# A change to a kernel

A Trainium2 kernel in raw Bass. Each change is traced through the code before it is run; then its result is given, and at the end why.

## The kernel

This version passes the check below. Parts that the changes do not touch are left out, as marked.

~~~python
from contextlib import ExitStack
import concourse.bass as bass
from concourse import mybir
P = 128
F32 = mybir.dt.float32
FR = mybir.dt.float32r
F16 = mybir.dt.float16
BF16 = mybir.dt.bfloat16
I32 = mybir.dt.int32
ALU = mybir.AluOpType
ACT = mybir.ActivationFunctionType
AX_X = mybir.AxisListType.X
H = 16
DH = 16
G = 4
EPS = 1e-5
MASK_BIG = float(2**19)
MAX_SCALE = 16.0
SCORE_ROWS = 112
MAX_ROW = SCORE_ROWS
MAX_SCALE_TWICE = 33632256.0
BLOCK_BIG = 1e30
def need(eng, sem, value, least):
    if least > 0:
        eng.wait_ge(sem, value)
def in_register(eng, value):
    return value if isinstance(value, int) else eng.to_reg(value)
def held(eng, value, most):
    return value if isinstance(value, int) else eng.snap(eng.to_reg(value), donate=True, min_val=0, max_val=most)
def settle(eng, sem, value):
    eng.wait_ge(sem, value)
def stage_steps(n_steps, offsets):
    last = max(offsets) + n_steps
    ramp = max(offsets) + 2
    cuts = sorted({o + n_steps for o in offsets} | {last})
    ranges = [(t, t + 1) for t in range(ramp)]
    at = ramp
    for c in cuts:
        if c - at < 4:
            ranges += [(t, t + 1) for t in range(at, c)]
        elif c > at:
            ranges += [(at, at + 1)] * ((c - at) % 2) + [(at + (c - at) % 2, c)]
        at = max(at, c)
    return ranges
def attention_phase(nc, layer, x_sb, ident_sb, stack, ins, scratch, scratch_w, B, S, D):
    NT = B * S // P
    TB = S // P
    KT = D // P
    EXP_TILES = [(0, 1), (2,), (3,)]
    VW = 2 * DH + 1
    OFF = dict(LD=0, LN=1, PR=5, VP=8, SM=10, MR=11, PV=12, TL=13, OT=16, OP=17)
    RANGES = stage_steps(NT, list(OFF.values()))
    def active(name, t0):
        return OFF[name] <= t0 < OFF[name] + NT
    with ExitStack() as ctx:
        ctx.enter_context(nc.cleanup_on_exit())
        def sb(name, shape, dt):
            return ctx.enter_context(nc.sbuf_tensor(f"L{layer}a_{name}", shape, dt))
        def sem(name):
            return nc.alloc_semaphore(name=f"L{layer}a_{name}")
        src = sb("src", [P, 2 * 2 * 2 * KT, S], FR)
        wqk = src[:, 0:4 * KT * P * 2 // S, :]
        wv = sb("wv", [P, 2, KT, D], FR)
        wo = sb("wo", [P, 2, KT, D], FR)
        wqk_now = sb("wqk_now", [P, 2 * KT, P], FR)
        vsrc = sb("vsrc", [P, 2 * KT, P], FR)
        osrc = sb("osrc", [P, D], F32)
        probs = sb("probs", [P, 2, TB, S], F32)
        plo = sb("plo", [P, 2, TB, S], F16)
        v16 = sb("v16", [P, 2 * TB * H, VW], F16)
        o_sb = sb("o_sb", [P, 2 * TB, D], F32)
        o_raw = sb("o_raw", [P, 2, TB, VW], F32)
        o_sum = sb("o_sum", [P, 2, TB, DH], F32)
        o_rec = sb("o_rec", [P, 2, TB], F32)
        oT = sb("oT", [P, 2, KT, P], FR)
        q32 = sb("q32", [P, S], F32)
        qhl = sb("qhl", [P, 2, S], F16)
        v32 = sb("v32", [P, D], F32)
        craw = sb("craw", [P, 2, KT, P], F32)
        xn = sb("xn", [P, D], F32)
        stat = sb("stat", [P, 6], F32)
        mv = sb("mv", [P, 2], F32)
        rstd = sb("rstd", [P, 2], F32)
        half = sb("half", [P, 1], F32)
        maskT, keep = None, None
        if layer == 0:
            maskT = sb("maskT", [P, TB, S], BF16)
            keep = o_sb[:, :, :].bitcast(BF16).rearrange("p a d -> p (a d)").rearrange("p (a s) -> p a s", s=S)[:, 0:TB, :]
            mraw = plo[:, :, :, :].rearrange("p a b s -> p (a b s)").bitcast(I32).rearrange("p (a s) -> p a s", a=TB)
            kept = sb("kept", [P, 1], F32)
            kept_all = sb("kept_all", [1, 1], I32)
            onesb = sb("onesb", [P, P], BF16)
            onesf = sb("onesf", [P, P], F32)
        nmax = sb("nmax", [P, 2, G * TB], BF16)
        mrow = sb("mrow", [G * TB, P], F16)
        identb = sb("identb", [P, P], BF16)
        bqk = sb("bqk", [P, 4], F32)
        bv_b = sb("bv_b", [P, D], F32)
        bo_b = sb("bo_b", [P, D], F32)
        rowany = sb("rowany", [P, 2, S], BF16)
        ps_t = ctx.enter_context(nc.psum_tensor(f"L{layer}a_ps_t", [P, 2, S], F32))
        ps_u = ctx.enter_context(nc.psum_tensor(f"L{layer}a_ps_u", [P, S], F32))
        ps_s = [ctx.enter_context(nc.psum_tensor(f"L{layer}a_ps_s{c}", [P, S], F32)) for c in range(2)]
        ps_o = ctx.enter_context(nc.psum_tensor(f"L{layer}a_ps_o", [P, 512], F32))
        ps_m = ctx.enter_context(nc.psum_tensor(f"L{layer}a_ps_m", [P, 512], F32))
        ps_n = ctx.enter_context(nc.psum_tensor(f"L{layer}a_ps_n", [P, 512], F32))
        w_in = sem("w_in")
        w_st = sem("w_st")
        w_hi, w_lo = sem("w_hi"), sem("w_lo")
        x_in, c_in = sem("x_in"), sem("c_in")
        bn, mvd, var1, rsd, xnd = sem("bn"), sem("mvd"), sem("var1"), sem("rsd"), sem("xnd")
        xt, xhi, xlo = sem("xt"), sem("xhi"), sem("xlo")
        chi, clo = sem("chi"), sem("clo")
        xb = sem("xb")
        wnow, vnow, onow = sem("wnow"), sem("vnow"), sem("onow")
        prj, q32d, qhi, qlo = sem("prj"), sem("q32d"), sem("qhi"), sem("qlo")
        scr_w, stk = sem("scr_w"), sem("stk")
        vprj, v32d, vhi, vlo = sem("vprj"), sem("v32d"), sem("vhi"), sem("vlo")
        scq, smax = sem("scq"), sem("smax")
        mtr, mev, mdm = sem("mtr"), sem("mev"), sem("mdm")
# ... lines 121 to 125 left out
        N_LOADS = 11 if layer == 0 else 10
        G_SETUP = 9 if layer == 0 else 4
        V_SETUP = 10 if layer == 0 else 1
        wraw = probs[:, :, :, :].rearrange("p a b s -> p (a b s)")
        wraw_qk = wraw[:, 0:4 * KT * P].rearrange("p (m k c) -> p m k c", m=4, k=KT)
        wraw_v = wraw[:, 1024:1024 + KT * D].rearrange("p (k c) -> p k c", k=KT)
        wraw_o = wraw[:, 1536:1536 + KT * D].rearrange("p (k c) -> p k c", k=KT)
        wqk_v = wqk.rearrange("p a s -> p (a s)").rearrange("p (m h k c) -> p m h k c", m=4, h=2, k=KT)
        ctxT = ins["ctxT"].rearrange("(k p) t -> p k t", p=P)
        scr = scratch.rearrange("a h (j d) s -> (a h) d j s", d=DH)
        scr_out = scratch.rearrange("a h p s -> a p h s")
        USES = dict(m=["OP", "PR", "OT"], n=["MR", "VP", "LN"])
        def users(bank, t0):
            return [u for u in USES[bank] if active(u, t0)]
        read_out = dict(MR=mev, PR=q32d, VP=v32d, LN=xlo, OT=olo, OP=xout)
        def steps(eng, body):
            for t0, t1 in RANGES:
                if t1 - t0 == 1:
                    body(t0, t0)
                else:
                    with eng.Fori(t0, t1 - 1, 2) as t:
                        body(t, t0)
                        body(t + 1, t0 + 1)
        def parity(i):
            return (i // TB) % 2
        def batch_end(i):
            return TB * (i // TB) + TB
        def prior_batch(i):
            return TB * ((i - TB) // TB)
        block = ctx.enter_context(nc.Block())
        @block.sync
        def _(sp):
            if layer == 0:
                sp.dma_start(mraw, ins["maskT"].rearrange("(k p) q -> p k q", p=P)).then_inc(w_in, 16)
            for m in range(4):
                w = ins["wqT" if m % 2 == 0 else "wkT"].rearrange("(k p) c -> p k c", p=P)
                sp.dma_start(wraw_qk[:, m], w[:, :, (m // 2) * P:(m // 2 + 1) * P]).then_inc(w_in, 16)
            sp.dma_start(wraw_v, ins["wvT"].rearrange("(k p) c -> p k c", p=P)).then_inc(w_in, 16)
            sp.dma_start(wraw_o, ins["woT"].rearrange("(k p) c -> p k c", p=P)).then_inc(w_in, 16)
            sp.dma_start(bqk[:, 0:4:2], ins["bq"].rearrange("(m p) -> p m", p=P),
                         allow_slow_non_contiguous=True).then_inc(w_in, 16)
            sp.dma_start(bqk[:, 1:4:2], ins["bk"].rearrange("(m p) -> p m", p=P),
                         allow_slow_non_contiguous=True).then_inc(w_in, 16)
            sp.dma_start(bv_b[:, :], ins["bv"].partition_broadcast(P)).then_inc(w_in, 16)
            sp.dma_start(bo_b[:, :], ins["bo"].partition_broadcast(P)).then_inc(w_in, 16)
            sp.wait_ge(w_hi, 1)
            sp.wait_ge(w_lo, 1)
            sp.dma_start(scratch_w.rearrange("m p c -> p m c"), wqk_v.rearrange("p m h k c -> p m (h k c)").bitcast(F32)).then_inc(w_st, 16)
            sp.wait_ge(w_st, 16)
            def body(t, t0):
                i, j = t - OFF["PR"], t0 - OFF["PR"]
                if active("PR", t0):
                    before = in_register(sp, i)
                    settle(sp, w_st, 16)
                    need(sp, prj, before, j)
                    sp.dma_start(wqk_now[:, :, :].rearrange("p a c -> p (a c)").bitcast(F32),
                                 scratch_w[bass.ds(i % 4, 1)].rearrange("m p c -> (m p) c")).then_inc(wnow, 16)
                i, j = t - OFF["VP"], t0 - OFF["VP"]
                if active("VP", t0):
                    before, upto = in_register(sp, i), in_register(sp, i + 1)
                    settle(sp, w_st, 16)
                    need(sp, vprj, before, j)
                    sp.wait_ge(chi, upto)
                    sp.wait_ge(clo, upto)
                    sp.dma_start(vsrc[:, :, :].bitcast(F32), src[:, bass.ds(parity(i) * 8 + 4, 2 * KT), bass.ds((i % TB) * P, P)].bitcast(F32)).then_inc(vnow, 16)
                i, j = t - OFF["LD"], t0 - OFF["LD"]
                if active("LD", t0):
                    need(sp, clo, i - 1, j - 1)
                    need(sp, c_in, 16 * i, 16 * j)
                    if layer == 0:
                        need(sp, x_in, 16 * i, 16 * j)
                        sp.dma_start(x_sb[:, bass.ds(i, 1), :], ins["x"][:, bass.ds(i, 1), :]).then_inc(x_in, 16)
                    sp.dma_start(craw[:, bass.ds(i % 2, 1)], ctxT[:, :, bass.ds(i * P, P)]).then_inc(c_in, 16)
                i, j = t - OFF["MR"], t0 - OFF["MR"]
                if active("MR", t0):
                    sp.wait_ge(mev, i + 1)
                    heads = parity(i) * 32 + ((i % 4) // 2) * 16 + (i % 2) * G
                    sp.dma_start(
                        stack[MAX_ROW:MAX_ROW + 1, bass.ds(heads, G), :].rearrange("o h (t q) -> o (h t) q", q=P),
                        mrow[:, :]).then_inc(mdm, 16)
                i, j = t - OFF["OT"], t0 - OFF["OT"]
                if active("OT", t0):
                    need(sp, otr, i, j)
                    sp.wait_ge(onm, G * batch_end(i))
                    sp.dma_start(osrc[:, :], o_sb[:, bass.ds(parity(i) * TB + i % TB, 1), :].rearrange("p a d -> p (a d)")).then_inc(onow, 16)
                i, j = t - OFF["PR"], t0 - OFF["PR"]
                if active("PR", t0):
                    stacked, upto = in_register(sp, 48 * i), in_register(sp, i + 1)
                    settle(sp, w_st, 16)
                    need(sp, stk, stacked, 48 * j)
                    sp.wait_ge(qhi, upto)
                    sp.wait_ge(qlo, upto)
                    sp.dma_start(scr_out[bass.ds(i % 2, 1)].rearrange("a p h s -> (a p) h s"), qhl[:, :, :]).then_inc(scr_w, 16)
                    scored = in_register(sp, 12 * (4 * ((i - 8) // 4) + 2 * ((i % 4) // 2) + 2))
                    written = in_register(sp, 16 * (i + 1))
                    settle(sp, w_st, 16)
                    need(sp, sck, scored, 12 * (4 * ((j - 8) // 4) + 2 * ((j % 4) // 2) + 2))
                    sp.wait_ge(scr_w, written)
                    dst = bass.ds((i % 8) * 8, 8)
                    is_k = i % 2
                    for r, half_no in enumerate([0, is_k, 1 - is_k]):
                        sp.dma_start(stack[r * DH:(r + 1) * DH, dst, :],
                                     scr[bass.ds(2 * (i % 2) + half_no, 1)].rearrange("a d j s -> (a d) j s")).then_inc(stk, 16)
            steps(sp, body)
            sp.wait_ge(scr_w, 16 * NT)
            sp.wait_ge(stk, 48 * NT)
        @block.tensor
        def _(pe):
            def split3(out, lhs, rhs, n):
                pairs = [(a, b, k) for a, b in ((0, 0), (0, 1), (1, 0)) for k in range(n)]
                for m, (a, b, k) in enumerate(pairs):
                    last = pe.matmul(out, lhs(a, k), rhs(b, k), start=(m == 0), stop=(m == len(pairs) - 1))
                return last
            def build(masked):
                def one_score(out, rows, a, b, at, mask_parts):
                    last = pe.matmul(out, stack[0:rows, bass.ds(a, 1), at * P:(at + 1) * P].rearrange("p a s -> p (a s)"),
                                     stack[0:rows, bass.ds(b, 1), :].rearrange("p a s -> p (a s)"),
                                     start=True, stop=not masked)
                    if masked:
                        for m, (o, lhs, rhs) in enumerate(mask_parts):
                            last = pe.matmul(o, lhs, rhs, start=False, stop=(m == len(mask_parts) - 1))
                    return last
                def first_q_head(i):
                    return held(pe, parity(i) * 32 + ((i % 4) // 2) * 16 + (i % 2) * G, 2 * 32 - 8 - G)
                def scores_q(t, t0, hh, tiles, head):
                    i, j = t - OFF["SM"], t0 - OFF["SM"]
                    if not active("SM", t0):
                        return
                    if hh == 0 and tiles[0] == 0:
# ... lines 255 to 262 left out
                def scores_k(t, t0, hh, c, head):
                    i, j = t - OFF["PV"], t0 - OFF["PV"]
                    if not active("PV", t0):
                        return
                    if hh == 0 and c == 0:
# ... lines 268 to 276 left out
                def times_v(i, j, hh):
                    m, m0 = G * i + hh, G * j + hh
                    pe.wait_ge(plo_v, m + 1)
                    pe.wait_ge(plo_g, m + 1)
                    need(pe, oev, m, m0)
                    if hh == 0:
                        pe.wait_ge(vhi, batch_end(i))
                        pe.wait_ge(vlo, batch_end(i))
                    hi = probs[:, hh % 2, :, :].bitcast(BF16)
                    for qt in range(TB):
                        for kt in range(TB):
                            for part in range(2):
                                if part == 0:
                                    lhs = hi[:, kt, 2 * qt * P + 1:2 * (qt + 1) * P:2]
                                else:
                                    lhs = plo[:, hh % 2, kt, qt * P:(qt + 1) * P]
                                v_at = parity(i) * TB * H + kt * H + (i % 4) * G + hh
                                last = pe.matmul(ps_o[:, qt * VW:(qt + 1) * VW], lhs,
                                                 v16[:, bass.ds(v_at, 1), :].rearrange("p a w -> p (a w)"),
                                                 start=(kt == 0 and part == 0), stop=(kt == TB - 1 and part == 1))
                    last.then_inc(pv, 1)
                def shared(name, t, t0):
                    bank = "m" if name in USES["m"] else "n"
                    at = users(bank, t0).index(name)
                    if at > 0:
                        before = users(bank, t0)[at - 1]
                        pe.wait_ge(read_out[before], t - OFF[before] + 1)
                        return
                    earlier = [r for r in RANGES if r[1] <= t0 and users(bank, r[0])]
                    if earlier and (t0, t0 + 1) not in [(r[0] + 1, r[0] + 2) for r in RANGES if r[1] > r[0] + 1]:
                        before = users(bank, earlier[-1][0])[-1]
                        pe.wait_ge(read_out[before], earlier[-1][1] - OFF[before])
                    if not isinstance(t, int):
                        before = users(bank, t0)[-1]
                        if t0 > OFF[before]:
                            pe.wait_ge(read_out[before], t - OFF[before])
                def max_rows(t, t0):
                    if active("MR", t0):
                        i = t - OFF["MR"]
                        pe.wait_ge(smax, 16 * (i + 1))
                        shared("MR", t, t0)
                        pe.matmul(ps_n[0:G * TB, 0:P], nmax[:, bass.ds(i % 2, 1), :].rearrange("p a c -> p (a c)"),
                                  identb[:, :], start=True, stop=True).then_inc(mtr, 1)
                def project(t, t0):
                    if active("PR", t0):
                        i = t - OFF["PR"]
                        for s in (xhi, xlo, chi, clo):
                            pe.wait_ge(s, batch_end(i))
                        pe.wait_ge(wnow, 16 * (i + 1))
                        shared("PR", t, t0)
                        base = parity(i) * 8 + (i % 2) * 4
                        split3(ps_m[:, :], lambda a, k: wqk_now[:, a * KT + k, :],
                               lambda b, k: src[:, bass.ds(base + b * KT + k, 1), :].rearrange("p a s -> p (a s)"), KT).then_inc(prj, 1)
                def project_v(t, t0):
                    if active("VP", t0):
                        i = t - OFF["VP"]
                        pe.wait_ge(vnow, 16 * (i + 1))
                        shared("VP", t, t0)
                        split3(ps_n[:, 0:D], lambda a, k: vsrc[:, a * KT + k, :], lambda b, k: wv[:, b, k, :], KT).then_inc(vprj, 1)
                def turn_x(t, t0):
                    if active("LN", t0):
                        i = t - OFF["LN"]
                        pe.wait_ge(xnd, i + 1)
                        shared("LN", t, t0)
                        for k in range(KT):
                            last = pe.transpose(ps_n[:, k * P:(k + 1) * P], xn[:, k * P:(k + 1) * P], ident_sb[:, :])
                        last.then_inc(xt, 1)
                def turn_o(t, t0):
                    if active("OT", t0):
                        i = t - OFF["OT"]
                        pe.wait_ge(onow, 16 * (i + 1))
                        shared("OT", t, t0)
                        for k in range(KT):
                            last = pe.transpose(ps_m[:, k * P:(k + 1) * P], osrc[:, k * P:(k + 1) * P], ident_sb[:, :])
                        last.then_inc(otr, 1)
                def project_o(t, t0):
                    if active("OP", t0):
                        i = t - OFF["OP"]
                        pe.wait_ge(ohi, i + 1)
                        pe.wait_ge(olo, i + 1)
                        shared("OP", t, t0)
                        split3(ps_m[:, 0:D], lambda a, k: oT[:, a, k, :], lambda b, k: wo[:, b, k, :], KT).then_inc(oprj, 1)
                def body(t, t0):
                    head_q = first_q_head(t - OFF["SM"]) if active("SM", t0) else None
                    head_k = first_q_head(t - OFF["PV"]) if active("PV", t0) else None
                    for hh in range(G):
                        scores_k(t, t0, hh, 0, head_k)
                        scores_q(t, t0, hh, (0, 1), head_q)
                        if hh == 0:
                            project_o(t, t0)
                        if hh == 2:
                            project_v(t, t0)
                        if hh == 3:
                            turn_o(t, t0)
                            turn_x(t, t0)
                        scores_k(t, t0, hh, 1, head_k)
                        scores_q(t, t0, hh, (2, 3), head_q)
                        scores_k(t, t0, hh, 2, head_k)
                        if hh == 0:
                            max_rows(t, t0)
                        if hh == 1:
                            project(t, t0)
                        if hh > 0 and active("PV", t0):
                            times_v(t - OFF["PV"], t0 - OFF["PV"], hh - 1)
                        if hh == 0 and active("TL", t0):
                            times_v(t - OFF["TL"], t0 - OFF["TL"], G - 1)
                return body
            if layer == 0:
                pe.wait_ge(setup_v, 1)
                pe.wait_ge(setup_g, 5)
                for kt in range(TB):
                    last = pe.matmul(ps_m[:, :], onesb[:, :], keep[:, kt, :], start=(kt == 0), stop=(kt == TB - 1))
                last.then_inc(setup_p, 1)
                pe.wait_ge(setup_v, 2)
# ... lines 391 to 402 left out
        def _(act):
            act.wait_ge(w_in, N_LOADS * 16)
            act.copy(wqk_v[:, :, 0], wraw_qk).then_inc(w_hi, 1)
            act.copy(wv[:, 0], wraw_v).then_inc(w_hi, 1)
            act.copy(wo[:, 0], wraw_o).then_inc(w_hi, 1)
            act.wait_ge(w_lo, 3)
            act.wait_ge(w_st, 16)
            def exponentials(t, t0, hh, c):
                i, j = t - OFF["PV"], t0 - OFF["PV"]
                if active("PV", t0):
                    m, m0 = G * i + hh, G * j + hh
                    act.wait_ge(sck, 3 * m + c + 1)
                    need(act, pv, m - 1, m0 - 1)
                    tiles = EXP_TILES[c]
                    act.activation(probs[:, hh % 2, tiles[0]:tiles[-1] + 1, :].rearrange("p a s -> p (a s)"),
                                   ps_t[:, :, :].rearrange("p a s -> p (a s)") if c == 0 else ps_u[:, :], ACT.Exp,
                                   scale=1.0 / DH**0.5).then_inc(pexp, 1)
            def take_o(i, j, hh):
                m, m0 = G * i + hh, G * j + hh
                act.wait_ge(pv, m + 1)
                need(act, onm, m - 1, m0 - 1)
                act.copy(o_raw[:, hh % 2, :, :], ps_o[:, 0:TB * VW].rearrange("p (a w) -> p a w", a=TB)).then_inc(oev, 1)
            def body(t, t0):
                for hh in range(G):
                    if hh < 2:
                        if active("TL", t0):
                            take_o(t - OFF["TL"], t0 - OFF["TL"], hh + 2)
                    elif active("PV", t0):
                        take_o(t - OFF["PV"], t0 - OFF["PV"], hh - 2)
                    exponentials(t, t0, hh, 0)
                    if hh == 0 and active("LN", t0):
                        i, j = t - OFF["LN"], t0 - OFF["LN"]
                        act.wait_ge(c_in, 16 * (i + 1))
                        need(act, prj, prior_batch(i), prior_batch(j))
                        need(act, vnow, 16 * (i - 7), 16 * (j - 7))
                        at = parity(i) * 8 + 4
                        act.copy(src[:, bass.ds(at, KT), bass.ds((i % TB) * P, P)], craw[:, bass.ds(i % 2, 1)].rearrange("p a k c -> p (a k) c")).then_inc(chi, 1)
                    exponentials(t, t0, hh, 1)
                    exponentials(t, t0, hh, 2)
                    if hh == 2 and active("PR", t0):
                        i, j = t - OFF["PR"], t0 - OFF["PR"]
                        act.wait_ge(q32d, i + 1)
                        need(act, scr_w, 16 * i, 16 * j)
                        act.copy(qhl[:, 0, :], q32[:, :]).then_inc(qhi, 1)
                    if hh == 3 and active("OT", t0):
                        i, j = t - OFF["OT"], t0 - OFF["OT"]
                        act.wait_ge(otr, i + 1)
                        need(act, oprj, i, j)
                        act.copy(oT[:, 0], ps_m[:, 0:D].rearrange("p (k c) -> p k c", k=KT)).then_inc(ohi, 1)
                    if hh == 3 and active("LN", t0):
                        i, j = t - OFF["LN"], t0 - OFF["LN"]
                        act.wait_ge(xt, i + 1)
                        need(act, prj, prior_batch(i), prior_batch(j))
                        act.copy(src[:, bass.ds(parity(i) * 8, KT), bass.ds((i % TB) * P, P)],
                                 ps_n[:, 0:D].rearrange("p (k c) -> p k c", k=KT)).then_inc(xhi, 1)
                    if hh == 3 and active("VP", t0):
                        i, j = t - OFF["VP"], t0 - OFF["VP"]
                        act.wait_ge(v32d, i + 1)
                        need(act, pv, 4 * G * ((i - TB) // TB), 4 * G * ((j - TB) // TB))
                        act.copy(v16[:, bass.ds(parity(i) * TB * H + (i % TB) * H, H), 0:DH],
                                 v32[:, :].rearrange("p (h d) -> p h d", d=DH)).then_inc(vhi, 1)
                    if hh == 0:
                        if active("MR", t0):
                            i, j = t - OFF["MR"], t0 - OFF["MR"]
                            act.wait_ge(mtr, i + 1)
                            need(act, mdm, 16 * i, 16 * j)
                            act.activation(mrow[:, :], ps_n[0:G * TB, 0:P], ACT.Copy, scale=-1.0 / MAX_SCALE).then_inc(mev, 1)
            steps(act, body)
        @block.vector
        def _(dve):
            if layer == 0:
# ... lines 474 to 478 left out
                dve.wait_ge(setup_p, 1)
                dve.tensor_scalar(rowany[:, 0, :], ps_m[:, :], 1.0, None, ALU.min).then_inc(setup_v, 1)
                dve.tensor_scalar(maskT[:, :, :], keep, 1.0, MASK_BIG, ALU.subtract, ALU.mult).then_inc(setup_v, 1)
                dve.wait_ge(setup_v, 4)
# ... lines 483 to 494 left out
            dve.wait_ge(w_hi, 2)
            dve.tensor_tensor(wv[:, 1], wraw_v, wv[:, 0].bitcast(F32), ALU.subtract).then_inc(w_lo, 1)
            dve.wait_ge(w_hi, 3)
            dve.tensor_tensor(wo[:, 1], wraw_o, wo[:, 0].bitcast(F32), ALU.subtract).then_inc(w_lo, 1)
            if layer == 0:
                dve.wait_ge(setup_w, 1)
            def maxima(t, t0, hh, tiles):
                i, j = t - OFF["SM"], t0 - OFF["SM"]
                if active("SM", t0):
                    for qt in tiles:
                        dve.wait_ge(scq, 16 * i + 4 * hh + qt + 1)
                        need(dve, mtr, i - 1 , j - 1)
                        col = hh * TB + qt
                        dve.tensor_reduce(nmax[:, bass.ds(i % 2, 1), col:col + 1].rearrange("p a c -> p (a c)"),
                                          ps_s[qt % 2][:, :], AX_X, ALU.max).then_inc(smax, 1)
            def remainder(i, hh):
                dve.wait_ge(pexp, 3 * (G * i + hh) + 3)
                p = probs[:, hh % 2, 2:4, :].rearrange("p a s -> p (a s)")
                dve.tensor_tensor(plo[:, hh % 2, 2:4, :].rearrange("p a s -> p (a s)"), p,
                                  p.bitcast(BF16)[:, 1::2], ALU.subtract).then_inc(plo_v, 1)
            def reciprocal(i, j, hh):
                m, m0 = G * i + hh, G * j + hh
                dve.wait_ge(oev, m + 1)
                need(dve, onm, m - 1, m0 - 1)
                dve.reciprocal(o_rec[:, hh % 2, :], o_raw[:, hh % 2, :, 2 * DH]).then_inc(orc, 1)
            def body(t, t0):
                for hh in range(G):
                    if hh == 0:
                        if active("TL", t0):
                            remainder(t - OFF["TL"], G - 1)
                    elif active("PV", t0):
                        remainder(t - OFF["PV"], hh - 1)
                    maxima(t, t0, hh, (0, 1))
                    if hh < 2:
                        if active("TL", t0):
                            reciprocal(t - OFF["TL"], t0 - OFF["TL"], hh + 2)
                    elif active("PV", t0):
                        reciprocal(t - OFF["PV"], t0 - OFF["PV"], hh - 2)
                    if hh == 2 and active("PR", t0):
                        i, j = t - OFF["PR"], t0 - OFF["PR"]
                        dve.wait_ge(prj, i + 1)
                        need(dve, qhi, i, j)
                        need(dve, qlo, i, j)
                        dve.scalar_tensor_tensor(out=q32[:, :], in0=ps_m[:, :], scalar=bqk[:, bass.ds(i % 4, 1)],
                                                 in1=rowany[:, bass.ds(i % 2, 1), :].rearrange("p a s -> p (a s)"),
                                                 op0=ALU.add, op1=ALU.mult).then_inc(q32d, 1)
# ... lines 541 to 546 left out
                    maxima(t, t0, hh, (2, 3))
                    if hh == 0 and active("OP", t0):
                        i, j = t - OFF["OP"], t0 - OFF["OP"]
                        dve.wait_ge(oprj, i + 1)
                        dve.wait_ge(xb, i + 1)
                        xi = x_sb[:, bass.ds(i, 1), :].rearrange("p a d -> p (a d)")
                        dve.tensor_tensor(xi, ps_m[:, 0:D], xi, ALU.add).then_inc(xout, 1)
                    if hh == 0 and active("LN", t0):
                        i, j = t - OFF["LN"], t0 - OFF["LN"]
# ... lines 556 to 558 left out
                        dve.bn_stats(stat[:, :], x_sb[:, bass.ds(i, 1), :].rearrange("p a d -> p (a d)")).then_inc(bn, 1)
                        upto = in_register(dve, i + 1)
                        settle(dve, w_in, N_LOADS * 16)
                        dve.wait_ge(bn, upto)
                        need(dve, xnd, i, j)
                        need(dve, var1, i, j)
                        dve.bn_aggr(mv[:, :], stat[:, :]).then_inc(mvd, 1)
                    if hh == 2 and active("VP", t0):
                        i, j = t - OFF["VP"], t0 - OFF["VP"]
                        dve.wait_ge(vprj, i + 1)
                        need(dve, vlo, i, j)
                        need(dve, vhi, i, j)
                        dve.tensor_tensor(v32[:, :], ps_n[:, 0:D], bv_b[:, :], ALU.add).then_inc(v32d, 1)
                    if hh == 3 and active("OT", t0):
                        i, j = t - OFF["OT"], t0 - OFF["OT"]
                        dve.wait_ge(ohi, i + 1)
                        dve.tensor_tensor(oT[:, 1], ps_m[:, 0:D].rearrange("p (k c) -> p k c", k=KT),
                                          oT[:, 0].bitcast(F32), ALU.subtract).then_inc(olo, 1)
                    if hh == 3 and active("LN", t0):
                        i, j = t - OFF["LN"], t0 - OFF["LN"]
                        dve.wait_ge(xhi, i + 1)
                        at = bass.ds(parity(i) * 8, KT)
                        to = bass.ds(parity(i) * 8 + KT, KT)
                        cols = bass.ds((i % TB) * P, P)
                        dve.tensor_tensor(src[:, to, cols], ps_n[:, 0:D].rearrange("p (k c) -> p k c", k=KT),
                                          src[:, at, cols].bitcast(F32), ALU.subtract).then_inc(xlo, 1)
            steps(dve, body)
        @block.gpsimd
        def _(pool):
# ... lines 588 to 604 left out
            def remainder(t, t0, hh):
                i, j = t - OFF["PV"], t0 - OFF["PV"]
                if active("PV", t0):
                    m, m0 = G * i + hh, G * j + hh
                    pool.wait_ge(pexp, 3 * m + 1)
                    p = probs[:, hh % 2, 0:2, :].rearrange("p a s -> p (a s)")
                    pool.tensor_tensor(plo[:, hh % 2, 0:2, :].rearrange("p a s -> p (a s)"), p,
                                       p.bitcast(BF16)[:, 1::2], ALU.subtract).then_inc(plo_g, 1)
            def normalise(i, j, hh):
                m, m0 = G * i + hh, G * j + hh
                pool.wait_ge(oev, m + 1)
                need(pool, onm, m - 1, m0 - 1)
                pool.tensor_tensor(o_sum[:, hh % 2], o_raw[:, hh % 2, :, 0:DH], o_raw[:, hh % 2, :, DH:2 * DH],
                                   ALU.add).then_inc(oad, 1)
                pool.wait_ge(oad, m + 1)
                pool.wait_ge(orc, m + 1)
                need(pool, onow, 16 * prior_batch(i), 16 * prior_batch(j))
                head = (i % 4) * G + hh
                pool.tensor_tensor(o_sb[:, bass.ds(parity(i) * TB, TB), bass.ds(head * DH, DH)], o_sum[:, hh % 2],
                                   o_rec[:, hh % 2, :].unsqueeze(2).to_broadcast([P, TB, DH]), ALU.mult).then_inc(onm, 1)
            def body(t, t0):
                for hh in range(G):
                    remainder(t, t0, hh)
                    if hh < 2:
                        if active("TL", t0):
                            normalise(t - OFF["TL"], t0 - OFF["TL"], hh + 2)
                    elif active("PV", t0):
                        normalise(t - OFF["PV"], t0 - OFF["PV"], hh - 2)
                    i, j = t - OFF["LN"], t0 - OFF["LN"]
                    if hh == 0 and active("LN", t0):
                        pool.wait_ge(chi, i + 1)
                        at = bass.ds(parity(i) * 8 + 4, KT)
                        to = bass.ds(parity(i) * 8 + 4 + KT, KT)
                        cols = bass.ds((i % TB) * P, P)
                        pool.tensor_tensor(src[:, to, cols], craw[:, bass.ds(i % 2, 1)].rearrange("p a k c -> p (a k) c"), src[:, at, cols].bitcast(F32),
                                           ALU.subtract).then_inc(clo, 1)
                    if hh == 1 and active("LN", t0):
                        upto = in_register(pool, i + 1)
                        settle(pool, w_in, N_LOADS * 16)
                        pool.wait_ge(mvd, upto)
                        need(pool, xnd, i, j)
                        pool.tensor_scalar(rstd[:, 0:1], mv[:, 1:2], EPS, None, ALU.add).then_inc(var1, 1)
                        pool.wait_ge(var1, i + 1)
                        pool.tensor_tensor(rstd[:, 1:2], rstd[:, 0:1], half[:, :], ALU.pow).then_inc(rsd, 1)
                    if hh == 3 and active("LN", t0):
                        pool.wait_ge(xnd, i + 1)
                        xi = x_sb[:, bass.ds(i, 1), :].rearrange("p a d -> p (a d)")
                        pool.tensor_tensor(xi, xi, bo_b[:, :], ALU.add).then_inc(xb, 1)
                    i, j = t - OFF["PR"], t0 - OFF["PR"]
                    if hh == 3 and active("PR", t0):
                        pool.wait_ge(qhi, i + 1)
                        pool.tensor_tensor(qhl[:, 1, :], q32[:, :], qhl[:, 0, :], ALU.subtract).then_inc(qlo, 1)
                    i, j = t - OFF["VP"], t0 - OFF["VP"]
                    if hh == 3 and active("VP", t0):
                        pool.wait_ge(vhi, i + 1)
                        heads = bass.ds(parity(i) * TB * H + (i % TB) * H, H)
                        pool.tensor_tensor(v16[:, heads, DH:2 * DH], v32[:, :].rearrange("p (h d) -> p h d", d=DH),
                                           v16[:, heads, 0:DH], ALU.subtract).then_inc(vlo, 1)
            steps(pool, body)
def ffn_phase(nc, layer, x_sb, ident_sb, ins, out, B, S, D, FF):
    TB = S // P
    KT = D // P
    NC = FF // P
    NB = 16
    TOPK = NB // 4
    ROUNDS = TB // 2
    OFF = dict(LN=0, MM=1, YT=2)
    RANGES = [(t, t + 1) for t in range(3)] + ([(3, B)] if B > 3 else [])
    RANGES += [(t, t + 1) for t in range(max(B, 3), B + 2)]
    def active(name, t0):
        return OFF[name] <= t0 < OFF[name] + B
    with ExitStack() as ctx:
        ctx.enter_context(nc.cleanup_on_exit())
        def sb(name, shape, dt):
            return ctx.enter_context(nc.sbuf_tensor(f"L{layer}f_{name}", shape, dt))
        def pb(name, shape, dt):
            return ctx.enter_context(nc.psum_tensor(f"L{layer}f_{name}", shape, dt))
        def sem(name):
            return nc.alloc_semaphore(name=f"L{layer}f_{name}")
        w1 = sb("w1", [P, 2, KT, FF], FR)
        w2 = sb("w2", [P, 2, NC, D], FR)
        w1raw = sb("w1raw", [P, KT, FF], F32)
        w2raw = sb("w2raw", [P, NC, D], F32)
# ... lines 688 to 693 left out
        xn = sb("xn", [P, TB, D], F32)
        xnT = sb("xnT", [P, 2 * 2 * KT, S], FR)
        h32 = sb("h32", [P, 2, S], F32)
        hT = sb("hT", [P, 2, 2, S], FR)
        if layer == 0:
            rwraw = sb("rwraw", [P, KT, NB], F32)
            rw = sb("rw", [P, 2, KT, NB], FR)
            rb = sb("rb", [NB, 1], F32)
            lgT = sb("lgT", [NB, S], F32)
# ... lines 703 to 724 left out
        N_LOADS = 6 if layer == 0 else 4
        N_SPLITS = 3 if layer == 0 else 2
        N_CONST = 7 if layer == 0 else 1
        def steps(eng, body):
            for t0, t1 in RANGES:
                if t1 - t0 == 1:
                    body(t0, t0)
                else:
                    with eng.Fori(t0, t1) as t:
                        body(t, t0)
        def parity(i):
            return i % 2
        block = ctx.enter_context(nc.Block())
# ... lines 738 to 747 left out
            def body(t, t0):
                if out is not None and active("YT", t0):
                    i = t - OFF["YT"]
                    sp.wait_ge(yout, ROUNDS * (i + 1))
                    sp.dma_start(out[:, bass.ds(i * TB, TB), :], x_sb[:, bass.ds(i * TB, TB), :]).then_inc(stored, 16)
# ... lines 753 to 756 left out
        def _(pe):
            def split3(out_ap, lhs, rhs, n, more=False, **flags):
                pairs = [(a, b, k) for a, b in ((0, 0), (0, 1), (1, 0)) for k in range(n)]
                for m, (a, b, k) in enumerate(pairs):
                    last = pe.matmul(out_ap, lhs(a, k), rhs(b, k), start=(m == 0), stop=(m == len(pairs) - 1 and not more))
                return last
            def turned(i, b, k):
                return xnT[:, bass.ds(parity(i) * 2 * KT + b * KT + k, 1), :].rearrange("p a s -> p (a s)")
            def first_product(i, j, c):
                n, n0 = NC * i + c, NC * j + c
# ... lines 767 to 771 left out
                need(pe, h32d, n - 1, n0 - 1)
                last = split3(ps_h[c % 2][:, :], lambda a, k: w1[:, a, k, c * P:(c + 1) * P],
                              lambda b, k: turned(i, b, k), KT, more=(layer == 0))
                if layer == 0:
                    last = pe.matmul(ps_h[c % 2][:, :], spread[:, c * P:(c + 1) * P],
                                     penT[:, bass.ds(parity(i), 1), :].rearrange("p a s -> p (a s)"), start=False, stop=True)
                last.then_inc(hp, 1)
            def second_product(i, j, c):
                n = NC * i + c
                pe.wait_ge(hhi, n + 1)
                pe.wait_ge(hlo, n + 1)
                if c == 0:
                    need(pe, yout, ROUNDS * i, ROUNDS * j)
                for tt in range(TB):
                    for m, (a, b) in enumerate(((0, 0), (0, 1), (1, 0))):
                        last = pe.matmul(ps_y[tt // 2][:, tt % 2, :], hT[:, c % 2, a, tt * P:(tt + 1) * P], w2[:, b, c, :],
                                         start=(c == 0 and m == 0 and tt % 2 == 0), stop=(c == NC - 1 and m == 2 and tt % 2 == 1),
                                         skip_group_check=True)
                last.then_inc(yp, 1)
            def turn_x(i, j, r):
                pe.wait_ge(xnd, TB * i + 2 * r + 2)
                need(pe, xhi, ROUNDS * (i - 1) + r + 1, ROUNDS * (j - 1) + r + 1)
                need(pe, xlo, ROUNDS * (i - 1) + r + 1, ROUNDS * (j - 1) + r + 1)
                for tt in range(2):
                    for k in range(KT):
                        last = pe.transpose(ps_x[r][:, tt, k, :], xn[:, 2 * r + tt, k * P:(k + 1) * P], ident_sb[:, :])
                last.then_inc(xt, 1)
            def logits(i, j):
                pe.wait_ge(xhi, ROUNDS * (i + 1))
                pe.wait_ge(xlo, ROUNDS * (i + 1))
                need(pe, pne, i, j)
                split3(ps_r[0:NB, :], lambda a, k: rw[:, a, k, :], lambda b, k: turned(i, b, k), KT).then_inc(lgp, 1)
            def turn_logits(i, j):
                settle(pe, const, N_CONST)
                pe.wait_ge(lge, i + 1)
                need(pe, lgc, i, j)
                for tt in range(TB):
                    last = pe.transpose(ps_q[:, tt * NB:(tt + 1) * NB], lgT[:, tt * P:(tt + 1) * P], ident_sb[0:NB, 0:NB])
                last.then_inc(lgt, 1)
            def turn_penalties(i, j):
                pe.wait_ge(pnd, i + 1)
                for tt in range(TB):
                    last = pe.transpose(ps_pen[0:NB, tt * P:(tt + 1) * P], pen[:, tt, :], identb[:, :])
                last.then_inc(pnt, 1)
# ... lines 816 to 818 left out
            def body(t, t0):
                i, j = t - OFF["MM"], t0 - OFF["MM"]
                l, l0 = t - OFF["LN"], t0 - OFF["LN"]
                for c in range(NC):
                    if active("MM", t0):
                        first_product(i, j, c)
                    if c == 0:
                        if active("YT", t0):
                            second_product(t - OFF["YT"], t0 - OFF["YT"], NC - 1)
                    elif active("MM", t0):
                        second_product(i, j, c - 1)
                    if active("LN", t0):
                        if c == 2:
                            turn_x(l, l0, 0)
                        if c == 3:
                            turn_x(l, l0, 1)
                        if layer == 0 and c == 5:
                            logits(l, l0)
                        if layer == 0 and c == 6:
                            turn_logits(l, l0)
                        if layer == 0 and c == 7:
                            turn_penalties(l, l0)
            steps(pe, body)
        @block.scalar
        def _(act):
# ... lines 844 to 848 left out
            def body(t, t0):
                i, j = t - OFF["MM"], t0 - OFF["MM"]
                l, l0 = t - OFF["LN"], t0 - OFF["LN"]
                for c in range(NC):
                    if active("MM", t0):
                        n, n0 = NC * i + c, NC * j + c
                        act.wait_ge(hp, n + 1)
                        need(act, hlo, n - 1, n0 - 1)
                        act.activation(h32[:, c % 2, :], ps_h[c % 2][:, :], ACT.Relu if layer == 0 else ACT.Gelu,
                                       bias=b1[:, c:c + 1]).then_inc(h32d, 1)
                        act.wait_ge(h32d, n + 1)
                        need(act, yp, n - 1, n0 - 1)
                        act.copy(hT[:, c % 2, 0, :], h32[:, c % 2, :]).then_inc(hhi, 1)
                    if active("LN", t0) and c in (3, 4):
                        r = c - 3
                        act.wait_ge(xt, ROUNDS * l + r + 1)
                        need(act, hp, NC * (l - 1), NC * (l0 - 1))
                        act.copy(xnT[:, bass.ds(parity(l) * 2 * KT, KT), 2 * r * P:(2 * r + 2) * P].rearrange("p k (t c) -> p t k c", t=2),
                                 ps_x[r][:, :, :, :]).then_inc(xhi, 1)
                    if active("LN", t0) and layer == 0 and c == 5:
                        act.wait_ge(lgp, l + 1)
                        need(act, lgt, l, l0)
                        act.activation(lgT[:, :], ps_r[0:NB, :], ACT.Identity, bias=rb[:, 0:1]).then_inc(lge, 1)
                    if active("LN", t0) and layer == 0 and c == 7:
                        act.wait_ge(pnt, l + 1)
                        act.copy(penT[0:NB, bass.ds(parity(l), 1), :].rearrange("p a s -> p (a s)"),
                                 ps_pen[0:NB, 0:S]).then_inc(pne, 1)
            steps(act, body)
        @block.vector
        def _(dve):
# ... lines 879 to 886 left out
            def body(t, t0):
                i, j = t - OFF["MM"], t0 - OFF["MM"]
                l, l0 = t - OFF["LN"], t0 - OFF["LN"]
                for c in range(NC):
                    if c == 0 and active("LN", t0):
# ... lines 892 to 895 left out
                        settle(dve, w_in, 16 * N_LOADS)
                        dve.wait_ge(bn, upto)
                        need(dve, xnd, TB * l, TB * l0)
                        need(dve, rsd, l, l0)
# ... lines 900 to 949 left out
        def _(pool):
# ... lines 951 to 966 left out
            def body(t, t0):
                l, l0 = t - OFF["LN"], t0 - OFF["LN"]
                if active("LN", t0):
                    upto, before = in_register(pool, TB * (l + 1)), in_register(pool, TB * l)
                    settle(pool, w_in, 16 * N_LOADS)
                    pool.wait_ge(mvd, upto)
                    need(pool, xnd, before, TB * l0)
                    pool.tensor_scalar(rstd[:, 0, :], mv[:, :, 1], EPS, None, ALU.add).then_inc(var1, 1)
                    pool.wait_ge(var1, l + 1)
                    pool.tensor_tensor(rstd[:, 1, :], rstd[:, 0, :], half[:, :], ALU.pow).then_inc(rsd, 1)
                    pool.wait_ge(xnd, TB * (l + 1))
                    xi = x_sb[:, bass.ds(TB * l, TB), :]
                    pool.tensor_tensor(xi, xi, b2_b[:, :, :].to_broadcast([P, TB, D]), ALU.add).then_inc(xb, 1)
            steps(pool, body)
def build(nc, x, ctxT, maskT, wq0, bq0, wk0, bk0, wv0, bv0, wo0, bo0, rw, rb, w1a, b1a, w2a, b2a,
          wq1, bq1, wk1, bk1, wv1, bv1, wo1, bo1, w1b, b1b, w2b, b2b, out):
    B, S, D = x.shape
    NT = B * S // P
    scratch = nc.dram_tensor("scratch", (2, 2, P, S), F16).ap()
    scratch_w = nc.dram_tensor("scratch_w", (4, P, 4 * P), F32).ap()
    with ExitStack() as ctx:
        x_sb = ctx.enter_context(nc.sbuf_tensor("x_sb", [P, NT, D], F32))
        ident_sb = ctx.enter_context(nc.sbuf_tensor("ident_sb", [P, P], F32))
        stack = ctx.enter_context(nc.sbuf_tensor("stack", [P, 2 * 4 * 8, S], F16))
# ... lines 991 to 995 left out
        ffn_phase(nc, 0, x_sb, ident_sb, dict(rw=rw, rb=rb, w1=w1a, b1=b1a, w2=w2a, b2=b2a), None, B, S, D, w1a.shape[1])
# ... lines 997 to 999 left out
        ffn_phase(nc, 1, x_sb, ident_sb, dict(w1=w1b, b1=b1b, w2=w2b, b2=b2b), outt, B, S, D, w1b.shape[1])
_LAYOUT = [
# ... lines 1002 to 1010 left out
def kernel(**inputs):
# ... lines 1012 to 1017 left out
    for name, how in _LAYOUT:
# ... lines 1019 to 1027 left out
        args.append(nc.dram_tensor(f"in_{name}", a.shape, _mybir.dt.from_np(a.dtype), kind="ExternalInput").ap())
    shape = inputs["x"].shape
    args.append(nc.dram_tensor("out_0", shape, _mybir.dt.float32, kind="ExternalOutput").ap())
# ... lines 1031 to 1034 left out
~~~

## The check

Each version is built for the chip and then run in the instruction-level simulator with its race detector on. The run must end, and the outputs must be finite and agree with the reference within bounds. A version can fail by a data race, a semaphore race, a deadlock, NaN or inf, wrong values, a read of memory that it has not written, or a refusal by the build. The simulator fills memory that was never written with NaN and refuses most reads of bytes that still belong to an earlier tile. The race detector takes semaphore waits and drains, with what follows from them, as order. Queue order serves between TensorE's matmuls and transposes, except in the row-tile case below; on another engine it does not order a compute instruction's write after an earlier compute instruction's read, whatever the distance. It also counts as data races, when nothing orders them, two engines on one PSUM bank and 32-partition quadrant, reads included; two matmuls from different row tiles of one tiling mode into one bank and quadrant; and two Pool instructions in which different Q7 cores both read or both write the same 16 partitions, the cores being counted from each operand's start partition. A wait on an engine's compute instruction covers its earlier compute instructions. Most reads of SBUF or PSUM bytes last written under another tensor's name are refused, padding included.

## Change 1, to the kernel above

~~~diff
--- before.py
+++ after.py
@@ -48,7 +48,7 @@
     KT = D // P
     EXP_TILES = [(0, 1), (2,), (3,)]
     VW = 2 * DH + 1
-    OFF = dict(LD=0, LN=1, PR=5, VP=8, SM=10, MR=11, PV=12, TL=13, OT=16, OP=17)
+    OFF = dict(LD=0, LN=1, PW=4, PR=5, VW=7, VP=8, SM=10, MR=11, PV=12, TL=13, OT=16, OP=17)
     RANGES = stage_steps(NT, list(OFF.values()))
     def active(name, t0):
         return OFF[name] <= t0 < OFF[name] + NT
@@ -62,8 +62,8 @@
         wqk = src[:, 0:4 * KT * P * 2 // S, :]
         wv = sb("wv", [P, 2, KT, D], FR)
         wo = sb("wo", [P, 2, KT, D], FR)
-        wqk_now = sb("wqk_now", [P, 2 * KT, P], FR)
-        vsrc = sb("vsrc", [P, 2 * KT, P], FR)
+        wqk_now = sb("wqk_now", [P, 2, 2 * KT, P], FR)
+        vsrc = sb("vsrc", [P, 2, 2 * KT, P], FR)
         osrc = sb("osrc", [P, D], F32)
         probs = sb("probs", [P, 2, TB, S], F32)
         plo = sb("plo", [P, 2, TB, S], F16)
@@ -173,21 +173,22 @@
             sp.dma_start(scratch_w.rearrange("m p c -> p m c"), wqk_v.rearrange("p m h k c -> p m (h k c)").bitcast(F32)).then_inc(w_st, 16)
             sp.wait_ge(w_st, 16)
             def body(t, t0):
-                i, j = t - OFF["PR"], t0 - OFF["PR"]
-                if active("PR", t0):
-                    before = in_register(sp, i)
+                i, j = t - OFF["PW"], t0 - OFF["PW"]
+                if active("PW", t0):
+                    before = in_register(sp, i - 1)
                     settle(sp, w_st, 16)
-                    need(sp, prj, before, j)
-                    sp.dma_start(wqk_now[:, :, :].rearrange("p a c -> p (a c)").bitcast(F32),
+                    need(sp, prj, before, j - 1)
+                    sp.dma_start(wqk_now[:, bass.ds(i % 2, 1)].rearrange("p a k c -> p (a k c)").bitcast(F32),
                                  scratch_w[bass.ds(i % 4, 1)].rearrange("m p c -> (m p) c")).then_inc(wnow, 16)
-                i, j = t - OFF["VP"], t0 - OFF["VP"]
-                if active("VP", t0):
-                    before, upto = in_register(sp, i), in_register(sp, i + 1)
+                i, j = t - OFF["VW"], t0 - OFF["VW"]
+                if active("VW", t0):
+                    before, upto = in_register(sp, i - 1), in_register(sp, i + 1)
                     settle(sp, w_st, 16)
-                    need(sp, vprj, before, j)
+                    need(sp, vprj, before, j - 1)
                     sp.wait_ge(chi, upto)
                     sp.wait_ge(clo, upto)
-                    sp.dma_start(vsrc[:, :, :].bitcast(F32), src[:, bass.ds(parity(i) * 8 + 4, 2 * KT), bass.ds((i % TB) * P, P)].bitcast(F32)).then_inc(vnow, 16)
+                    sp.dma_start(vsrc[:, bass.ds(i % 2, 1)].rearrange("p a k c -> p (a k) c").bitcast(F32),
+                                 src[:, bass.ds(parity(i) * 8 + 4, 2 * KT), bass.ds((i % TB) * P, P)].bitcast(F32)).then_inc(vnow, 16)
                 i, j = t - OFF["LD"], t0 - OFF["LD"]
                 if active("LD", t0):
                     need(sp, clo, i - 1, j - 1)
@@ -325,14 +326,14 @@
                         pe.wait_ge(wnow, 16 * (i + 1))
                         shared("PR", t, t0)
                         base = parity(i) * 8 + (i % 2) * 4
-                        split3(ps_m[:, :], lambda a, k: wqk_now[:, a * KT + k, :],
+                        split3(ps_m[:, :], lambda a, k: wqk_now[:, bass.ds(i % 2, 1), a * KT + k, :].rearrange("p a c -> p (a c)"),
                                lambda b, k: src[:, bass.ds(base + b * KT + k, 1), :].rearrange("p a s -> p (a s)"), KT).then_inc(prj, 1)
                 def project_v(t, t0):
                     if active("VP", t0):
                         i = t - OFF["VP"]
                         pe.wait_ge(vnow, 16 * (i + 1))
                         shared("VP", t, t0)
-                        split3(ps_n[:, 0:D], lambda a, k: vsrc[:, a * KT + k, :], lambda b, k: wv[:, b, k, :], KT).then_inc(vprj, 1)
+                        split3(ps_n[:, 0:D], lambda a, k: vsrc[:, bass.ds(i % 2, 1), a * KT + k, :].rearrange("p a c -> p (a c)"), lambda b, k: wv[:, b, k, :], KT).then_inc(vprj, 1)
                 def turn_x(t, t0):
                     if active("LN", t0):
                         i = t - OFF["LN"]
~~~

### Trace

1. The diff, hunk by hunk.
   - `OFF` gains `PW=4` and `VW=7`; `stage_steps` and `active` read it.
   - `wqk_now` and `vsrc` go from `[P, 2 * KT, P]` to `[P, 2, 2 * KT, P]`.
   - The SP weight fetch moves to stage PW, waits `prj` at i-1, writes slot i % 2 and increments `wnow`.
   - The SP value-source copy moves to stage VW, waits `vprj` at i-1, keeps the `chi`/`clo` waits, writes slot i % 2 and increments `vnow`.
   - `project` and `project_v` read slot i % 2. Their waits, `wnow` and `vnow` at 16(i+1), are unchanged.

2. Is the step schedule still sound? `H * DH` and the layouts give D = 256, KT = 2; S = 512 and TB = 4 follow from the one-bank tensors. `ramp` is max offset 17 + 2 = 19, above both new offsets, so every stage has started before any loop. The cuts gain NT+4 and NT+7. With NT = 32 as a trial, the ranges are singles 0..18, then (19,20), (20,32), and singles from 32 on: 33 to 36 is three steps, 36 to 37 one, 37 to 39 two. Each new stage ends on a cut, so `active(name, t0)` stays constant across a loop. `shared` recomputes from the same `RANGES`, and PW and VW are in neither bank list. The string key "VW" does not touch the integer `VW`. The schedule holds.

3. Are the shapes and operands legal? `wqk_now[:, bass.ds(i % 2, 1)]` is [P,1,4,128] and flattens to 512 words, matching a scratch row of `4 * P`. The `vsrc` slot becomes [P,4,128], matching four rows of `src` by 128 columns. In the matmuls, the indexed slice is [P,1,128] and flattens to [P,128], unit step, FR, the same form as the dynamic `src` operand. Partitions are still dim 0. DMA access to SBUF is legal.

4. Space. Each buffer grows by 2048 bytes per partition. The attention total for layer 0, with the new sizes: stack 65536, src 32768, wv+wo 8192, wqk_now+vsrc 8192, osrc 1024, probs 16384, plo 8192, v16 8448, o_sb 8192, o_raw+o_sum+o_rec 1600, oT 2048, q32+qhl 4096, v32 1024, craw 2048, xn 1024, maskT 4096, onesb+onesf 768, small tensors 644, biases 2048, rowany 2048, ident 512. This sums to 178884. `x_sb` adds 1024·NT; B is not printed. At NT = 32 the sum is 211652 against about 208 KiB (as the Trainium skill's "SBUF — State Buffer" gives it), leaving about 1,200 bytes before small padding. At NT = 16 there is ample room. A larger B would already have been over before the change, so no refusal is shown.

5. Slot reuse in `wqk_now`. DMA i overwrites the slot read by project i-2. `need(sp, prj, before, j - 1)` waits for prj >= i-1, the completion of projects 0..i-2. For i = 0 and 1 there is no earlier reader and the wait is skipped; at i = 2 it is prj >= 1; at i = 21 it is prj >= 20; at the last i = NT-1 it is NT-2. Writes after reads are ordered. `vprj` closes the same question for `vsrc`.

6. Does the earlier stage deadlock? PW of tile i runs at step i+4 and waits for project i-2, which is at step i+3. VW of tile i runs at step i+7 and waits for `project_v` i-2 at step i+6, and for `chi`/`clo` of LN i at step i+1. PE at those steps needs only earlier or equal SP steps. No cycle appears.

7. Is `src` overwritten while the copy reads it? ACT waits `need(act, vnow, 16 * (i - 7), 16 * (j - 7))` before writing tile i over tile i-8. By count this names copy i-8, issued at step i-1, ahead of LN at step i+1. Whether the count really identifies that copy depends on how many DMAs share `vnow` in flight, taken next.

8. How many DMAs are in flight on `wnow`? Before the change, SP waited prj >= i before issuing DMA i. Project i-1 had itself waited wnow >= 16i, so all earlier increments had landed. Now DMA i waits only for project i-2, which proves wnow >= 16(i-1) and says nothing of DMA i-1.
   - First trip: DMA 0 is issued at step 4.
   - SP then runs LD(4) at step 4, waiting clo >= 3, c_in >= 64 and, in layer 0, x_in >= 64; none of these follows from DMA 0.
   - At step 5, PW(1) has i-1 = 0, so the `prj` wait is skipped, `w_st` at 16 is old, and DMA 1 is issued.
   - Only after that does SP reach PR(0) and its waits on `qhi` and `scr_w`.
   - PE at step 5 executes `pe.wait_ge(wnow, 16)`. DMA 0 and DMA 1 can both be contributing.

9. Could queue order repair this? The Trainium skill's page "DMA: Bandwidth & Descriptors" states that a DMA's increment is the sum of completions from engines finishing independently, and that with two DMAs in flight on one semaphore a wait can pass before the earlier has fully landed. Both transfers are issued by SP, and that page denies completion order per issuing engine. So 16 can be reached as, say, 15 from DMA 0 and 1 from DMA 1. The wait is met by different increments.

10. Middle trip: at i = 21, SP waits prj >= 20, passed through project 19 and wnow >= 320. DMA 20 goes out at step 24 and DMA 21 at step 25. SP's waits between them are PR(19), with `qhi`/`qlo` at 20 and `scr_w` at 320, plus LD, MR and OT; the `scr_w` one counts a store that SP issues after DMA 20. `project` 20 then waits wnow >= 336, with DMA 21 issued behind that `scr_w` wait. The last pair, NT-2 and NT-1, has PR(NT-3) and its `scr_w` wait between.

11. `vnow` has waits of the same form. VW(0) at step 7 and VW(1) at step 8 are separated by no wait on `vnow` or on `vprj` of tile 0. The `chi`/`clo` waits at 2 concern LN work only. Between the two copies SP also issues PR(2)'s store and waits `scr_w` >= 48, so PE's `pe.wait_ge(vnow, 16)` at step 8 is not shown to be met by mixed increments. A data race follows from the pair on `wnow` in step 8: `project` could read a slot DMA 0 is still writing.

12. Weighing: layout, slot reuse, schedule and progress close. The surviving fault is two DMAs outstanding on `wnow` with a wait on the intermediate value 16, first met at `project` for tile 0. The unordered read of `wqk_now` is its consequence. The semaphore ambiguity is present as soon as DMA 1 is issued, so the forecast is a semaphore race, with a data race as the second candidate.

Verdict before the run: it fails with a semaphore race (chance of passing: 5 in 100).

### Result

The version was refused by the build.

~~~text
AssertionError: a register-held lhsT / LDWEIGHTS address is not supported with float32r operands
  line 147, in steps: body(t, t0)
  line 379, in body: project(t, t0)
  line 329, in project: split3(ps_m[:, :], lambda a, k: wqk_now[:, bass.ds(i % 2, 1), a * KT + k, :].rearrange("p a c -> p (a c)"),
  line 238, in split3: last = pe.matmul(out, lhs(a, k), rhs(b, k), start=(m == 0), stop=(m == len(pairs) - 1))
~~~

## Trying a fix

The build refuses `split3`'s stationary operand: `wqk_now[:, bass.ds(i % 2, 1), ...]` in `project` is float32r, and in a loop i = t - 5 is register-held. Step 3 compared it with `src`, which is the moving operand. `project_v` repeats the slip with `vsrc`. The slot must be known at build. `steps` advances t by 2 from t0, so t and t0 always share parity: (t0 - OFF) % 2 names the slot as an integer. Behind the refusal waits the semaphore fault of steps 8 to 11: DMA 1 on `wnow` is issued while DMA 0 may still count towards 16. Making SP wait for 16i before DMA i, as the `craw` load does on `c_in`, orders each increment after those already counted, with both slots and earlier stages kept.

~~~diff
--- before.py
+++ after.py
@@ -176,4 +176,5 @@
                 i, j = t - OFF["PW"], t0 - OFF["PW"]
                 if active("PW", t0):
+                    need(sp, wnow, 16 * i, 16 * j)
                     before = in_register(sp, i - 1)
                     settle(sp, w_st, 16)
@@ -183,4 +184,5 @@
                 i, j = t - OFF["VW"], t0 - OFF["VW"]
                 if active("VW", t0):
+                    need(sp, vnow, 16 * i, 16 * j)
                     before, upto = in_register(sp, i - 1), in_register(sp, i + 1)
                     settle(sp, w_st, 16)
@@ -327,5 +329,5 @@
                         shared("PR", t, t0)
                         base = parity(i) * 8 + (i % 2) * 4
-                        split3(ps_m[:, :], lambda a, k: wqk_now[:, bass.ds(i % 2, 1), a * KT + k, :].rearrange("p a c -> p (a c)"),
+                        split3(ps_m[:, :], lambda a, k: wqk_now[:, (t0 - OFF["PR"]) % 2, a * KT + k, :],
                                lambda b, k: src[:, bass.ds(base + b * KT + k, 1), :].rearrange("p a s -> p (a s)"), KT).then_inc(prj, 1)
                 def project_v(t, t0):
@@ -334,5 +336,5 @@
                         pe.wait_ge(vnow, 16 * (i + 1))
                         shared("VP", t, t0)
-                        split3(ps_n[:, 0:D], lambda a, k: vsrc[:, bass.ds(i % 2, 1), a * KT + k, :].rearrange("p a c -> p (a c)"), lambda b, k: wv[:, b, k, :], KT).then_inc(vprj, 1)
+                        split3(ps_n[:, 0:D], lambda a, k: vsrc[:, (t0 - OFF["VP"]) % 2, a * KT + k, :], lambda b, k: wv[:, b, k, :], KT).then_inc(vprj, 1)
                 def turn_x(t, t0):
                     if active("LN", t0):
~~~

Both stationary addresses become constants, and the slot matches SP's i % 2 on every trip. SP's new waits name only its own earlier DMAs, so they add no cycle, and one increment at a time is open on `wnow` and on `vnow`. Slot reuse still rests on `prj` and `vprj`. Remaining risks are register pressure on SP from two more wait values and the tight SBUF total of step 4; both look small, so a pass is likely. Chance of passing: 84 in 100.

The patched version passed the check.

The pass confirms that the patched version builds and runs clean; it was not run on a chip. The constant slots cure the refusal. The waits at `16 * i` on `wnow` and `vnow` answer steps 8 to 11, but no run tested them alone. They give up two transfers in flight at once per stream; one semaphore per slot would be another place to mend. Both slots and the earlier stages stay.

## Why change 1 failed

The build's own message is the source of the rule: with float32r operands, the lhsT address must be known when the kernel is built. Before the change both operands had one slot, at fixed addresses such as `wqk_now[:, a * KT + k, :]`. The register-held lhsT operands in the printed lines, `stack` and `nmax`, are `F16` and `BF16`, and the register-held float32r `src` is the rhs in `project`.

On a chip. The build refuses this version, so no program exists and nothing reaches a chip.

The trace in hindsight. Step 3 went wrong. It called the indexed slice "the same form as the dynamic `src` operand", and so closed legality on shape and unit step without asking which side of the matmul the operand stands on. SP even copied `src` into `vsrc` and a `scratch_w` row into `wqk_now` at fixed places before use, a sign that the dynamic choice was kept out of that operand.

Step 12 then ranked a race first, though a build refusal comes before any run.

Step 10's list of SP's waits between DMA 20 and DMA 21 is incomplete: it leaves out VW(17), which waits for `vprj` at 16 and for `chi` and `clo` at 18. None of these three waits proves that DMA 20 has landed; the fault shown is that of the first trip, in step 8.

One inference in step 4 is false: "A larger B would already have been over before the change". The two buffers add 4096 bytes together. At NT = 36 (B = 9) the same sum gives 211652 before the change, which fits in about 208 KiB, and 215748 after it, which does not. Step 4 therefore did not close space for every B; the patched version, with the same buffers, passed, so space is not a fault here.

The second fault, of steps 8 to 11, follows from the printed lines and the Trainium skill's page on DMA, but no run showed it, because the refusal came first. In the patched version each transfer waits until the previous one has landed, so its increments are ordered after those that the waits on `wnow` and `vnow` count.

To carry over. When a change indexes a float32r matmul operand inside a register loop, for a second slot or for any other reason, check whether it is the lhsT and whether its address rests on Python integers alone or on a register value. A dynamic rhs, or a dynamic lhsT of a 16-bit dtype, is no precedent for it.
